# Attention look-up of per-node scores: bf16 one-hot and a three-part bf16 split table in place of fp32 matmuls, with the PSUM layout, DVE readers and link counts that go with it

A Trainium2 kernel in raw Bass, reviewed for correctness before it was run.

## The reference

~~~python
import numpy as np
import jax
import jax.numpy as jnp
def _softmax(x, axis=-1):
    return jax.nn.softmax(x, axis=axis)
def _gelu(x):
    return jax.nn.gelu(x, approximate=True)
def _silu(x):
    return jax.nn.silu(x)
def _sigmoid(x):
    return jax.nn.sigmoid(x)
def _layernorm(x, axis=-1, eps=1e-05):
    m = jnp.mean(x, axis=axis, keepdims=True)
    v = jnp.var(x, axis=axis, keepdims=True)
    return (x - m) / jnp.sqrt(v + eps)
def _scatter_add(tgt, idx, src, axis=0):
    return tgt.at[idx].add(src)
def _segment_sum(src, seg, n):
    return jax.ops.segment_sum(src, seg, n)
kernel_name = 'mk_gnn_preln_d2_gnn_r32_5983df'
def setup_inputs(seed: int=0):
    np.random.seed(seed)
    _w = jnp.asarray
    def _rec_inputs():
        import jax
        import jax.numpy as jnp
        _gk = jax.random.key(seed)
        x = -0.0003713 + 1 * jax.random.normal(jax.random.fold_in(_gk, 1), (3125, 128), jnp.float32)
        src = jax.random.randint(jax.random.fold_in(_gk, 2), (50000,), 0, 3125, jnp.int32)
        dst = jax.random.randint(jax.random.fold_in(_gk, 3), (50000,), 0, 3125, jnp.int32)
        _o = jnp.argsort(dst, stable=True)
        src = src[_o]
        dst = dst[_o]
        edge_attr_4 = jax.random.uniform(jax.random.fold_in(_gk, 11), (50000, 4), jnp.float32, 0.0, 1)
        edge_weight = jax.random.uniform(jax.random.fold_in(_gk, 13), (50000,), jnp.float32, 0.0, 0.999998)
        return (x, src, dst, edge_attr_4, edge_weight)
    x, src, dst, edge_attr_4, edge_weight = _rec_inputs()
    def _L0_gnn_setup():
        import jax, jax.numpy as jnp
        import numpy as np
        N_NODES = 3125
        N_EDGES = 50000
        HIDDEN = 128
        N_ETYPES = 4
        N_STEPS = 4
        def _gru_cell(x, h, W_ih, W_hh, b_ih, b_hh):
            gi = x @ W_ih.T + b_ih
            gh = h @ W_hh.T + b_hh
            ir, iz, inn = jnp.split(gi, 3, axis=1)
            hr, hz, hn = jnp.split(gh, 3, axis=1)
            r = jax.nn.sigmoid(ir + hr)
            z = jax.nn.sigmoid(iz + hz)
            n = jnp.tanh(inn + r * hn)
            return (1.0 - z) * n + z * h
        key = jax.random.key(seed)
        ks = jax.random.split(key, 10)
        s = 1.0 / np.sqrt(HIDDEN)
        node_feat = jax.random.normal(ks[0], (N_NODES, HIDDEN), dtype=jnp.float32)
        edge_index = jax.random.randint(ks[1], (2, N_EDGES), 0, N_NODES)
        edge_feat = jax.random.uniform(ks[2], (N_EDGES, N_ETYPES), dtype=jnp.float32)
        W_edge = jax.random.uniform(ks[3], (N_ETYPES, HIDDEN, HIDDEN), minval=-s, maxval=s, dtype=jnp.float32)
        b_edge = jax.random.uniform(ks[4], (N_ETYPES, HIDDEN), minval=-s, maxval=s, dtype=jnp.float32)
        W_ih = jax.random.uniform(ks[5], (3 * HIDDEN, HIDDEN), minval=-s, maxval=s, dtype=jnp.float32)
        W_hh = jax.random.uniform(ks[6], (3 * HIDDEN, HIDDEN), minval=-s, maxval=s, dtype=jnp.float32)
        b_ih = jax.random.uniform(ks[7], (3 * HIDDEN,), minval=-s, maxval=s, dtype=jnp.float32)
        b_hh = jax.random.uniform(ks[8], (3 * HIDDEN,), minval=-s, maxval=s, dtype=jnp.float32)
        return {'node_feat': node_feat, 'edge_index': edge_index, 'edge_feat': edge_feat, 'W_edge': W_edge, 'b_edge': b_edge, 'W_ih': W_ih, 'W_hh': W_hh, 'b_ih': b_ih, 'b_hh': b_hh}
    _L0_gnn_all = _L0_gnn_setup()
    _L0_gnn_in = {k: v for k, v in _L0_gnn_all.items() if k in ('W_edge', 'b_edge', 'W_ih', 'W_hh', 'b_ih', 'b_hh')}
    del _L0_gnn_all
    def _L1_gnn_setup():
        import jax, jax.numpy as jnp
        import numpy as np
        N_NODES = 50000
        N_EDGES = 25000
        IN_F = 128
        OUT_F = 32
        HEADS = 4
        NEG_SLOPE = 0.2
        EPS = 1e-16
        key = jax.random.key(seed)
        k1, k2, k3, k4, k5 = jax.random.split(key, 5)
        x = jax.random.normal(k1, (N_NODES, IN_F), dtype=jnp.float32)
        edge_index = jax.random.randint(k2, (2, N_EDGES), 0, N_NODES, dtype=jnp.int64)
        edge_weights = jax.random.uniform(k3, (N_EDGES,), dtype=jnp.float32)
        lim_w = 1.0 / np.sqrt(IN_F)
        W = jax.random.uniform(k4, (HEADS, IN_F, OUT_F), dtype=jnp.float32, minval=-lim_w, maxval=lim_w)
        lim_a = np.sqrt(6.0 / (2 * OUT_F + 1))
        a = jax.random.uniform(k5, (HEADS, 2 * OUT_F), dtype=jnp.float32, minval=-lim_a, maxval=lim_a)
        return {'x': x, 'edge_index': edge_index, 'edge_weights': edge_weights, 'W': W, 'a': a}
    _L1_gnn_all = _L1_gnn_setup()
    _L1_gnn_in = {k: v for k, v in _L1_gnn_all.items() if k in ('W', 'a')}
    del _L1_gnn_all
    return {'x': x, 'src': src, 'dst': dst, 'edge_attr_4': edge_attr_4, 'edge_weight': edge_weight, 'L0_gnn_W_edge': _L0_gnn_in['W_edge'], 'L0_gnn_b_edge': _L0_gnn_in['b_edge'], 'L0_gnn_W_ih': _L0_gnn_in['W_ih'], 'L0_gnn_W_hh': _L0_gnn_in['W_hh'], 'L0_gnn_b_ih': _L0_gnn_in['b_ih'], 'L0_gnn_b_hh': _L0_gnn_in['b_hh'], 'L1_gnn_W': _L1_gnn_in['W'], 'L1_gnn_a': _L1_gnn_in['a']}
def reference(x, src, dst, edge_attr_4, edge_weight, L0_gnn_W_edge, L0_gnn_b_edge, L0_gnn_W_ih, L0_gnn_W_hh, L0_gnn_b_ih, L0_gnn_b_hh, L1_gnn_W, L1_gnn_a):
    import jax
    import jax.numpy as jnp
    def _L0_gnn_ref(node_feat, edge_index, edge_feat, W_edge, b_edge, W_ih, W_hh, b_ih, b_hh):
        import jax, jax.numpy as jnp
        import numpy as np
        N_NODES = 3125
        N_EDGES = 50000
        HIDDEN = 128
        N_ETYPES = 4
        N_STEPS = 4
        def _gru_cell(x, h, W_ih, W_hh, b_ih, b_hh):
            gi = x @ W_ih.T + b_ih
            gh = h @ W_hh.T + b_hh
            ir, iz, inn = jnp.split(gi, 3, axis=1)
            hr, hz, hn = jnp.split(gh, 3, axis=1)
            r = jax.nn.sigmoid(ir + hr)
            z = jax.nn.sigmoid(iz + hz)
            n = jnp.tanh(inn + r * hn)
            return (1.0 - z) * n + z * h
        etypes = jnp.argmax(edge_feat, axis=1)
        src, dst = (edge_index[0], edge_index[1])
        N = node_feat.shape[0]
        h = node_feat
        for _ in range(N_STEPS):
            trans = jnp.einsum('nd,tod->tno', h, W_edge) + b_edge[:, None, :]
            msg = trans[etypes, src]
            a = jax.ops.segment_sum(msg, dst, num_segments=N)
            h = _gru_cell(a, h, W_ih, W_hh, b_ih, b_hh)
        return h
    def _L1_gnn_ref(x, edge_index, edge_weights, W, a):
        import jax, jax.numpy as jnp
        import numpy as np
        N_NODES = 50000
        N_EDGES = 25000
        IN_F = 128
        OUT_F = 32
        HEADS = 4
        NEG_SLOPE = 0.2
        EPS = 1e-16
        num_nodes = x.shape[0]
        src, tgt = (edge_index[0], edge_index[1])
        h = jnp.einsum('nf,hfo->nho', x, W)
        a_src, a_tgt = (a[:, :OUT_F], a[:, OUT_F:])
        e_src = jnp.einsum('nho,ho->nh', h, a_src)
        e_tgt = jnp.einsum('nho,ho->nh', h, a_tgt)
        e = jax.nn.leaky_relu(e_src[src] + e_tgt[tgt], NEG_SLOPE)
        e = e * edge_weights[:, None]
        m = jax.ops.segment_max(e, tgt, num_segments=num_nodes)
        exp_e = jnp.exp(e - m[tgt])
        denom = jax.ops.segment_sum(exp_e, tgt, num_segments=num_nodes)
        att = exp_e / (denom[tgt] + EPS)
        weighted = h[src] * att[:, :, None]
        agg = jax.ops.segment_sum(weighted, tgt, num_segments=num_nodes)
        return agg.reshape(num_nodes, HEADS * OUT_F)
    edge_index = jnp.stack([src, dst])
    h = jnp.maximum(_layernorm(x, axis=-1), 0.0)
    x = x + _L0_gnn_ref(h, edge_index, edge_attr_4, L0_gnn_W_edge, L0_gnn_b_edge, L0_gnn_W_ih, L0_gnn_W_hh, L0_gnn_b_ih, L0_gnn_b_hh)
    h = jnp.maximum(_layernorm(x, axis=-1), 0.0)
    x = x + _L1_gnn_ref(h, edge_index, edge_weight, L1_gnn_W, L1_gnn_a)
    return x
_drawn_inputs = setup_inputs
def setup_inputs(seed=0):
    import zlib
    import numpy as np
    out = dict(_drawn_inputs(seed))
    spreads = {}
    factors = {'edge_weight': 3.974, 'L1_gnn_a': 3.433}
    for name, (base, spread) in spreads.items():
        noise = np.random.default_rng([zlib.crc32(name.encode()), seed]).standard_normal(out[name].shape)
        drawn = base * np.exp(spread * noise) if base else spread * noise
        out[name] = jnp.asarray(drawn.astype(out[name].dtype))
    for name, factor in factors.items():
        out[name] = (out[name] * factor).astype(out[name].dtype)
    return out
~~~

## The kernel before

This version passed the check below.

Parts that the change does not touch are left out, as marked.

~~~python
from contextlib import ExitStack
import concourse.bass as bass
from concourse import mybir
fp32 = mybir.dt.float32
bf16 = mybir.dt.bfloat16
i32 = mybir.dt.int32
ALU = mybir.AluOpType
ACT = mybir.ActivationFunctionType
AX = mybir.AxisListType
P = 128
N, E, D = 3125, 50000, 128
TYPES, STEPS = 4, 4
HEADS, OUT_F = 4, 32
SLOPE, LN_EPS, DEN_EPS = 0.2, 1e-5, 1e-16
WIN, BLK = 64, 32
BANK = 512
OWN = BANK - WIN
CHUNKS = -(-N // OWN)
NP = CHUNKS * OWN
NT = -(-NP // P)
ROWS = [min(P, NP - P * t) for t in range(NT)]
NBLK = NP // BLK
NWIN = NP // WIN
NG, HALF = 14, 14
G = 2 * HALF
TILES = NG * G
QT = HALF // 2
PAIRS = HALF // 2
RING = 5
SCORES = HALF * HEADS
R1 = D + HEADS
BIG = 2.0 ** 100
REGS = 16
NQ = TILES // 4
assert NG * G >= -(-E // P) and NQ <= P and NP >= N
class Order:
    def __init__(self, eng, sem):
        self.eng, self.sem, self.n, self.loops = eng, sem, 0, 0
    def mark(self, ins):
        ins.then_inc(self.sem, 1)
        self.n += 1
    def wait(self):
        self.eng.wait_ge(self.sem, self.loops + self.n)
    def link(self, ins):
        self.mark(ins)
        self.wait()
    def enter(self, i, per):
        was = (self.loops, self.n, per)
# ... lines 49 to 54 left out
def gnn_kernel(nc, x, src_t, dst_t, dst_rows, attr_t, ew_t, we_t, be, wih_t, whh_t, bih, bhh, w1, a1, out,
               force_rounds=None):
    ctx = ExitStack()
    with ctx:
        def sb(name, shape, dt=fp32):
            return ctx.enter_context(nc.sbuf_tensor(name, shape, dt))
        def sem(name):
            return ctx.enter_context(nc.semaphore(name))
        tab0 = nc.dram_tensor("tab0", (NP * TYPES, D), fp32, kind="Internal").ap()
        tab1 = nc.dram_tensor("tab1", (NP, D), fp32, kind="Internal").ap()
        tab_s = nc.dram_tensor("tab_s", (NP, HEADS), fp32, kind="Internal").ap()
        tab_t = nc.dram_tensor("tab_t", (NP, HEADS), fp32, kind="Internal").ap()
# ... lines 67 to 95 left out
        start_col = sb("start_col", [1, NWIN], i32)
        zeros = sb("zeros", [P, BANK], bf16)
        eps = sb("eps", [P, 1])
        neg_big = sb("neg_big", [P, 1])
        one = sb("one", [P, 1])
        xs = sb("xs", [P, NT, D])
        nrm = sb("nrm", [P, NT, D])
        stats = sb("stats", [P, NT, 6])
        mv = sb("mv", [P, NT, 2])
        rstd = sb("rstd", [P, NT])
        h_t = sb("h_t", [P, NP])
        agg_t = sb("agg_t", [P, NP])
        spill = sb("spill", [P, CHUNKS, WIN])
        gh = sb("gh", [P, 3, NP])
        over_gh = gh[:, :, :].rearrange("p g n -> p (g n)")
        n_pick, n_wmsg, n_hot_t = PAIRS * HEADS * P // 2, G * D, PAIRS * P
        pick = over_gh[0:2 * SCORES, 0:n_pick].bitcast(bf16).rearrange("p (j f b n) -> p j f b n", j=PAIRS, f=HEADS, b=2)
        wmsg = over_gh[:, n_pick:n_pick + n_wmsg].rearrange("p (k d) -> p k d", d=D)
        hot_t = over_gh[:, n_pick + n_wmsg:n_pick + n_wmsg + n_hot_t].rearrange("p (j e) -> p j e", e=P)
        rz = sb("rz", [P, 3, 2, OWN])
        cand = sb("cand", [P, 2, OWN])
        dlt = sb("dlt", [P, OWN])
        we_s = sb("we_s", [P, TYPES * D])
        be_s = sb("be_s", [P, TYPES * D])
        wih_s = sb("wih_s", [P, 3 * D])
        whh_s = sb("whh_s", [P, 3 * D])
        bih_s = sb("bih_s", [P, 3])
        bhh_s = sb("bhh_s", [P, 3])
        bgh = sb("bgh", [P, 3])
        w1_s = sb("w1_s", [P, D + 2 * HEADS])
        a_s = sb("a_s", [P, 2, HEADS, OUT_F])
        wa = sb("wa", [P, 2, HEADS, OUT_F])
        stage = [sb(f"stage{h}", [P, HALF], i32) for h in range(2)]
        msg = sb("msg", [P, G, D])
        srow = sb("srow", [P, G, HEADS])
        hot = sb("hot", [P, G, WIN])
        neg = sb("neg", [P, G, WIN], bf16)
        rel_w = sb("rel_w", [P, G])
        tabst = sb("tabst", [P, 3, TYPES * D])
        scr = sb("scr", [P, HALF, HEADS])
        lgt = sb("lgt", [P, HALF, HEADS])
        logits = sb("logits", [P, TILES, HEADS])
        etg = sb("etg", [P, HALF, HEADS])
        parts = sb("parts", [P, 3, SCORES], bf16)
        part12_t = sb("part12_t", [2 * SCORES, P], bf16)
        part3_t = sb("part3_t", [SCORES, P], bf16)
        ex = sb("ex", [P, G, HEADS])
        pmax = sb("pmax", [P, PAIRS, HEADS])
        m_acc = sb("m_acc", [P, NBLK * HEADS])
        d_acc = sb("d_acc", [P, NBLK * HEADS])
        look_a = sb("look_a", [P, NBLK, HEADS])
        look_b = sb("look_b", [P, NBLK, HEADS])
        t32 = sb("t32", [BLK, NBLK, HEADS])
        sh = sb("sh", [BLK, 3, NBLK, HEADS])
        den = sb("den", [P, NT, HEADS])
        ps = ctx.enter_context(nc.psum_tensor("ps", [P, 8, BANK], fp32))
        acc = ps[:, :, :].rearrange("p b c -> p (b c)")
        hot_ps = ps[:, 7, 0:n_hot_t // 2].bitcast(bf16).rearrange("p (j e) -> p j e", e=P)
        etg_ps = ps[:, RING, 0:SCORES]
        part_ps = ps[:, RING + 1, 0:P].bitcast(bf16).rearrange("p (b e) -> p b e", e=P)
        max_ps = ps[:, 7, 0:SCORES]
        den_ps = ps[:, 7, SCORES:SCORES + PAIRS * HEADS]
        s_ld_e, s_ld_x, s_ld_w = sem("s_ld_e"), sem("s_ld_x"), sem("s_ld_w")
        s_pool = sem("s_pool")
        s_const = sem("s_const")
        s_dve = sem("s_dve")
        s_win, s_winb, s_flag = sem("s_win"), sem("s_winb"), sem("s_flag")
        s_xt, s_var, s_sd, s_nrm, s_nt, s_relu = (sem(f"s_{n}") for n in ("xt", "var", "sd", "nrm", "nt", "relu"))
        s_xadd = sem("s_xadd")
        s_h = sem("s_h")
        s_tp, s_tf = sem("s_tp"), sem("s_tf")
        s_tw = [sem(f"s_tw{i}") for i in range(3)]
        s_gh, s_ghf = sem("s_gh"), sem("s_ghf")
        s_arr = [sem(f"s_arr{q}") for q in range(4)]
        s_idx = [sem(f"s_idx{h}") for h in range(2)]
        s_hot = [sem(f"s_hot{h}") for h in range(2)]
        s_used = [sem(f"s_used{h}") for h in range(2)]
        s_sum, s_ev, s_agg = sem("s_sum"), sem("s_ev"), sem("s_agg")
        s_gi, s_pre, s_sig, s_npre, s_tanh = (sem(f"s_{n}") for n in ("gi", "pre", "sig", "npre", "tanh"))
        s_lp, s_lf = sem("s_lp"), sem("s_lf")
# ... lines 176 to 182 left out
        def chunk_of(t):
            return (P * t + ROWS[t] - 1) // OWN
        def rounds_loop(eng, rounds, body):
            if rounds == 1:
                body(0)
            else:
                with eng.Fori(0, rounds, 1) as w:
                    body(w)
        def places(eng, table, g, h, top):
            loaded = nc.values_load_multi_w_load_instructions(
                table[0:1, bass.ds(g * 2 + h, 1), :].rearrange("p a b -> p (a b)"), engines=[eng.engine],
                min_val=0, max_val=top)[1]
            return loaded[0:HALF]
        def either(eng, program, order=None):
            eng.wait_ge(s_flag, 1)
            before = order.n if order else 0
            if force_rounds:
                return program(force_rounds)
            flag = eng.value_load(narrow[0:1, 0:1], min_val=0, max_val=1)
            with eng.If(flag):
# ... lines 203 to 233 left out
        def _(sp):
# ... lines 235 to 259 left out
            for i in range(3):
                sp.wait_ge(s_lw[i], 48 * tab_uses[i])
            sp.dma_start(t32[:], tab_t.rearrange("(c p) h -> p c h", p=BLK)).then_inc(s_t32, 16)
            sp.wait_ge(s_fin, NT - 1)
            sp.dma_start(out[0:full * P, :].rearrange("(t p) d -> p t d", p=P), nrm[:, 0:full, :]).then_inc(s_out, 16)
# ... lines 265 to 268 left out
        def _(pool):
# ... lines 270 to 275 left out
            pool.affine_select(out=ident[:], in_=ident[:], compare_op=ALU.not_equal, fill=1.0, base=0,
                               pattern=[[-1, P]], channel_multiplier=1).then_inc(s_pool, 1)
            def wait_on(sem, value):
                value = pool.snap(value)
                pool.keepalive_nop([pool.lower_val_access(value)])
                pool.wait_ge(s_pool, 5)
                pool.wait_ge(sem, value)
            def gathers(n, table, to):
                for h in range(2):
                    wait_on(s_idx[h], n + 1)
# ... lines 286 to 302 left out
        def _(act):
# ... lines 304 to 315 left out
            def program(rounds):
# ... lines 317 to 338 left out
                def start(n_hot, n, h):
# ... lines 340 to 342 left out
                    act.wait_ge(s_otp, n + 1)
                    act.activation(hot_t[:], hot_ps, ACT.Identity, scale=1 / BIG, bias=one[:, 0:1]).then_inc(s_ot, 1)
                def max_start(g, h, w):
                    start((g + STEPS * NG) * rounds + w + 1, (g * 2 + h) * rounds + w, h)
                def max_finish(g, h, w):
                    act.wait_ge(s_ltp, (g * 2 + h) * rounds + w + 1)
                    act.activation(part12_t[:], part_ps[0:2 * SCORES, 0, :], ACT.Copy)
                    act.activation(part3_t[:], part_ps[0:SCORES, 1, :], ACT.Copy).then_inc(s_lt, 1)
                def sum_start(g, h, w):
                    start((g + (STEPS + 1) * NG) * rounds + w + 1, 2 * NG * rounds + (g * 2 + h) * rounds + w, h)
                def sum_finish(g, h, w):
                    act.wait_ge(s_shift, (g * 2 + h) * rounds + w + 1)
                    act.activation(ex[:, h * HALF:(h + 1) * HALF, :], lgt[:], ACT.Exp).then_inc(s_ex, 1)
                skewed(nc.scalar, rounds, max_start, lambda g, h, w: None, max_finish)
                skewed(nc.scalar, rounds, sum_start, lambda g, h, w: None, sum_finish)
# ... lines 358 to 362 left out
        def _(pe):
# ... lines 364 to 382 left out
            def close_sums():
                for c in range(CHUNKS):
                    mm(ps[:, c, :], zeros[:, 0:P], zeros[:], start=False, stop=True).then_inc(s_sum, 1)
            def program(rounds):
                def columns(g, h, w):
# ... lines 388 to 395 left out
                def add_half(n, g, h):
                    def one(w):
# ... lines 398 to 401 left out
                        for k in range(HALF):
                            slot = h * HALF + k
                            last = mm(acc[:, bass.ds(cols[k], WIN)], msg[:, slot, 0:D], hot[:, slot, :], start=False, stop=False)
                        last.then_inc(s_used[h], 1)
                    rounds_loop(nc.tensor, rounds, one)
                with nc.tensor.Fori(0, STEPS, 1) as st:
                    for t in range(NT):
                        pe.wait_ge(s_h, st * CHUNKS + chunk_of(t) + 1)
                        if t >= 2:
                            pe.wait_ge(s_tf, st * NT + t - 1)
                        mm(ps[0:ROWS[t], 6 + t % 2, :], h_t[:, P * t:P * t + ROWS[t]], we_s[:],
                           start=True, stop=True).then_inc(s_tp, 1)
                    for m in range(3 * CHUNKS):
                        g, c = m % 3, m // 3
                        if m >= 6:
                            pe.wait_ge(s_ghf, st * (3 * CHUNKS) + m - 5)
                        mm(ps[:, m % 6, 0:OWN], whh_s[:, D * g:D * (g + 1)], h_t[:, OWN * c:OWN * (c + 1)],
                           start=True, stop=True).then_inc(s_gh, 1)
                    pe.wait_ge(s_ghf, (st + 1) * (3 * CHUNKS))
                    pe.wait_ge(s_tf, (st + 1) * NT)
# ... lines 422 to 427 left out
                    for c in range(CHUNKS):
# ... lines 429 to 432 left out
                        for g in range(3):
                            last = mm(ps[:, 3 * (c % 2) + g, 0:OWN], wih_s[:, D * g:D * (g + 1)],
                                      agg_t[:, OWN * c:OWN * (c + 1)], start=True, stop=True)
                        last.then_inc(s_gi, 1)
                norm(1)
                for t in range(NT):
                    pe.wait_ge(s_relu, NT + t + 1)
                    if t >= 2:
                        pe.wait_ge(s_lf, t - 1)
                    mm(ps[0:ROWS[t], t % 2, 0:R1 + HEADS], h_t[:, P * t:P * t + ROWS[t]], w1_s[:],
                       start=True, stop=True).then_inc(s_lp, 1)
                pe.wait_ge(s_lf, NT)
                def start(n, g, h, w, at):
                    where = node_places(g, h, w)
                    pe.wait_ge(s_neg, n + 1)
                    for j in range(PAIRS):
                        s0 = h * HALF + 2 * j
                        last = nc.tensor.transpose(hot_ps[:, j, :], neg[:, s0:s0 + 2, :].rearrange("p a b -> p (a b)"),
                                                   ident4[:, 0, :])
                    last.then_inc(s_otp, 1)
                    pe.wait_ge(s_ot, n + 1)
                    for k in range(HALF):
                        flat = (look_a, look_b)[k % 2][:, :, :].rearrange("p c f -> p (c f)")
                        last = mm(at[:, k * HEADS:(k + 1) * HEADS], hot_t[:, k // 2, :],
                                  flat[:, bass.ds(where[k], HEADS)], start=True, stop=True)
                    last.then_inc(s_lk, 1)
                def max_start(g, h, w):
                    start((g * 2 + h) * rounds + w, g, h, w, etg_ps)
                def max_finish(g, h, w):
                    have = pe.snap((g * 2 + h) * rounds + w + 1)
                    pe.wait_ge(s_look, 1)
                    pe.wait_ge(s_lgt, have)
                    nc.tensor.transpose(part_ps[0:2 * SCORES, 0, :], parts[:, 0:2, :].rearrange("p a b -> p (a b)"), ident4[:, 0, :])
                    nc.tensor.transpose(part_ps[0:SCORES, 1, :], parts[:, 2, :], ident4[:, 0, :]).then_inc(s_ltp, 1)
                def max_work(g, h, w):
                    n = (g * 2 + h) * rounds + w
                    pe.wait_ge(s_lt, n + 1)
                    for j in range(PAIRS):
                        bank = ps[:, j % RING, :]
                        if j >= RING:
                            pe.wait_ge(s_bcf, n * PAIRS + j - RING + 1)
                        s0 = h * HALF + 2 * j
                        mm(bank, neg[:, s0:s0 + 2, :].rearrange("p a b -> p (a b)"),
                           ident4[:].rearrange("p a b -> p (a b)"), start=True, stop=False)
                        for hd in range(HEADS):
                            at = bank[:, P * hd:P * (hd + 1)]
                            rows = pick[:, j, hd, :, :].rearrange("p a b -> p (a b)")
                            mm(at, rows, part12_t[:], start=False, stop=False)
                            last = mm(at, rows[0:SCORES, :], part3_t[:], start=False, stop=(hd == HEADS - 1))
                        last.then_inc(s_bc, 1)
                pe.wait_ge(s_look, 1)
                skewed(nc.tensor, rounds, max_start, max_work, max_finish)
                pe.wait_ge(s_look, 2)
                open_sums()
                def sum_start(g, h, w):
                    start(2 * NG * rounds + (g * 2 + h) * rounds + w, g, h, w, max_ps)
                def sum_finish(g, h, w):
                    pe.wait_ge(s_ex, (g * 2 + h) * rounds + w + 1)
                    for k in range(HALF):
                        slot = h * HALF + k
                        lo = WIN * (k % 2)
                        last = mm(den_ps[lo:lo + WIN, HEADS * (k // 2):HEADS * (k // 2 + 1)], hot[:, slot, :], ex[:, slot, :],
                                  start=True, stop=True)
                    last.then_inc(s_den, 1)
                def sum_work(g, h, w):
                    cols = columns(g, h, w)
                    pe.wait_ge(s_wm, (g * 2 + h) * rounds + w + 1)
                    for k in range(HALF):
                        slot = h * HALF + k
                        last = mm(acc[:, bass.ds(cols[k], WIN)], wmsg[:, slot, :], hot[:, slot, :], start=False, stop=False)
                    last.then_inc(s_used[h], 1)
                skewed(nc.tensor, rounds, sum_start, sum_work, sum_finish)
                close_sums()
# ... lines 506 to 517 left out
            for q in range(4):
                last = mm(ps[:, 0, NQ * q:NQ * (q + 1)], win_f[:, q:q + 1].to_broadcast([NQ, P]),
                          ident[0:NQ, 0:NQ], start=True, stop=True)
            last.then_inc(s_winb, 1)
            nc.tensor.transpose(ps[0:1, 1, 0:NQ], over[:, 4:5], ident[0:NQ, 0:NQ]).then_inc(s_winb, 1)
            norm(0)
            either(pe, program)
        @block.vector
        def _(dve):
# ... lines 527 to 529 left out
            def norm(n):
                for t in range(NT):
                    if n:
                        dve.wait_ge(s_xt, t + 1)
                        tt(xs[0:ROWS[t], t, :], xs[0:ROWS[t], t, :], ps[0:ROWS[t], t % 4, 0:P], ALU.add).then_inc(s_xadd, 1)
                        dve.wait_ge(s_xadd, t + 1)
                    nc.vector.bn_stats(stats[:, t, :], xs[:, t, :]).then_inc(s_dve, 1)
                    order.n += 1
                order.wait()
                for t in range(NT):
                    last = nc.vector.bn_aggr(mv[:, t, :], stats[:, t, :])
                last.then_inc(s_var, 1)
                dve.wait_ge(s_sd, n + 1)
                link(nc.vector.reciprocal(rstd[:], rstd[:]))
                for t in range(NT):
                    ts(nrm[:, t, :], xs[:, t, :], mv[:, t, 0:1], rstd[:, t:t + 1], ALU.subtract, ALU.mult).then_inc(s_nrm, 1)
            def overlaps(st):
                dve.wait_ge(s_ev, (st + 1) * CHUNKS)
                for c in range(1, CHUNKS):
                    tt(agg_t[:, OWN * c:OWN * c + WIN], agg_t[:, OWN * c:OWN * c + WIN], spill[:, c - 1, :],
                       ALU.add).then_inc(s_agg, 1)
            def program(rounds):
                def acc_places(g, h, w):
# ... lines 553 to 567 left out
                def stage_idx(n, g, h, idx):
                    cp(stage[h][:], idx[:, bass.ds(g * G + h * HALF, HALF)]).then_inc(s_idx[h], 1)
                extra = 0 if rounds == 1 else 1
                with nc.vector.Fori(0, STEPS, 1) as st:
                    step = order.enter(st, extra * 2 * NG * rounds + 3 * CHUNKS)
                    for t in range(NT):
                        dve.wait_ge(s_tp, st * NT + t + 1)
                        if t >= 3:
                            dve.wait_ge(s_tw[t % 3], st * (16 * tab_uses[t % 3]) + 16 * (t // 3))
                        tt(tabst[0:ROWS[t], t % 3, :], ps[0:ROWS[t], 6 + t % 2, :], be_s[0:ROWS[t], :], ALU.add).then_inc(s_tf, 1)
                    with nc.vector.Fori(0, NG, 1) as g:
                        it = order.enter(g, extra * 2 * rounds)
                        for h in range(2):
# ... lines 581 to 583 left out
                            def one(w):
                                was = order.enter(w, extra)
                                free_half(n, h, w)
                                build_hot(n, g, h, w)
# ... lines 588 to 591 left out
                    for i in range(CHUNKS + 2):
                        if i < CHUNKS:
# ... lines 594 to 597 left out
                            for g in range(2):
                                last = tt(rz[:, c % 3, g, :], ps[:, 3 * (c % 2) + g, 0:OWN], gh[:, g, OWN * c:OWN * (c + 1)], ALU.add)
                            last.then_inc(s_pre, 1)
                        if 1 <= i <= CHUNKS:
                            c = i - 1
                            dve.wait_ge(s_sig, st * CHUNKS + c + 1)
                            if c >= 2:
                                dve.wait_ge(s_h, (st + 1) * CHUNKS + c - 1)
                            link(tt(cand[:, c % 2, :], rz[:, c % 3, 0, :], gh[:, 2, OWN * c:OWN * (c + 1)], ALU.mult))
                            tt(cand[:, c % 2, :], cand[:, c % 2, :], ps[:, 3 * (c % 2) + 2, 0:OWN], ALU.add).then_inc(s_npre, 1)
                        if i >= 2:
                            c = i - 2
                            own = slice(OWN * c, OWN * (c + 1))
                            dve.wait_ge(s_tanh, st * CHUNKS + c + 1)
                            if c >= 1:
                                dve.wait_ge(s_h, (st + 1) * CHUNKS + c)
                            link(tt(dlt[:], h_t[:, own], cand[:, c % 2, :], ALU.subtract))
                            link(tt(dlt[:], dlt[:], rz[:, c % 3, 1, :], ALU.mult))
                            tt(h_t[:, own], cand[:, c % 2, :], dlt[:], ALU.add).then_inc(s_h, 1)
                    order.leave(step, STEPS)
                for h in range(2):
                    free_half(STEPS * NG, h, 0)
                    stage_idx(STEPS * NG, 0, h, src_i)
                norm(1)
                def place():
                    for table, p0 in ((look_a, 0), (look_b, 2 * BLK)):
                        cp(table[p0:p0 + BLK, :, :], t32[:])
                        last = cp(table[p0 + BLK:p0 + 2 * BLK, 0:NBLK - 1, :], t32[:, 1:NBLK, :])
                    return last
                def merge(table, op):
                    v = table[:].rearrange("p (c f) -> p c f", f=HEADS)
                    for q in range(3):
                        mark(cp(sh[:, q, :, :], v[BLK * (q + 1):BLK * (q + 2), :, :]))
                    order.wait()
                    link(tt(t32[:], v[0:BLK, :, :], sh[:, 1, :, :], op))
                    link(tt(t32[:, 1:, :], t32[:, 1:, :], sh[:, 0, 0:NBLK - 1, :], op))
                    link(tt(t32[:, 1:, :], t32[:, 1:, :], sh[:, 2, 0:NBLK - 1, :], op))
                first, second = (ident[0:2 * SCORES, SCORES * i:SCORES * (i + 1)].rearrange("p (j b f) -> p j b f", b=2, f=HEADS)
                                 for i in range(2))
                for b in range(2):
                    for j in range(PAIRS):
                        last = tt(pick[:, j, :, b, :], first[:, j, b, :].unsqueeze(2).to_broadcast([2 * SCORES, HEADS, WIN]),
                                  second[:, j, b, :].unsqueeze(2).to_broadcast([2 * SCORES, HEADS, WIN]), ALU.add)
                mark(last)
                dve.wait_ge(s_t32, 16)
                place().then_inc(s_look, 1)
                def logits_of(to, g, h, target):
                    link(tt(scr[:], target, srow[:, h * HALF:(h + 1) * HALF, :], ALU.add))
                    link(stt(lgt[:], scr[:], SLOPE, scr[:], ALU.mult, ALU.max))
                    return tt(to, lgt[:], ew[:, bass.ds(g * G + h * HALF, HALF)].unsqueeze(2).to_broadcast([P, HALF, HEADS]), ALU.mult)
                def stored(g, h):
                    return logits[:, bass.ds(g * G + h * HALF, HALF), :]
                def scatter(table, part, where, j, op):
                    order.wait()
                    for b in range(2):
                        lo = WIN * b
                        at = table[lo:lo + WIN, bass.ds(where[2 * j + b], HEADS)]
                        last = tt(at, at, part[lo:lo + WIN, :], op)
                    mark(last)
                def max_start(g, h, w):
                    build_hot(g + STEPS * NG, g, h, w)
                def next_rows(g, h, n):
                    stage_idx(n + 1, g + 1, h, src_i)
                def max_finish(g, h, w):
                    n = (g * 2 + h) * rounds + w
                    for q in (2 * h, 2 * h + 1):
                        dve.wait_ge(s_arr[q], (g + STEPS * NG + 1) * (16 * QT))
                    dve.wait_ge(s_lk, n + 1)
                    target = etg_ps.rearrange("p (k f) -> p k f", f=HEADS)
                    if rounds > 1:
                        mark(tt(etg[:], etg[:], target, ALU.add))
                    link(logits_of(lgt[:], g, h, target))
                    flat = lgt[:].rearrange("p k f -> p (k f)")
                    rest = scr[:].rearrange("p k f -> p (k f)")
                    if rounds == 1:
                        cp(stored(g, h), lgt[:])
                    link(cp(parts[:, 0, :], flat))
                    link(tt(rest, flat, parts[:, 0, :], ALU.subtract))
                    link(cp(parts[:, 1, :], rest))
                    tt(parts[:, 2, :], rest, parts[:, 1, :], ALU.subtract).then_inc(s_lgt, 1)
                    if rounds == 1:
                        next_rows(g, h, g + STEPS * NG)
                def max_half(g, h):
                    order.wait()
                    link(logits_of(lgt[:], g, h, etg[:]))
                    mark(cp(stored(g, h), lgt[:]))
                    link(nc.vector.memset(etg[:], 0.0))
                    next_rows(g, h, g + STEPS * NG)
                def max_work(g, h, w):
                    n = (g * 2 + h) * rounds + w
                    where = acc_places(g, h, w)
                    for j in range(PAIRS + 1):
                        if j < PAIRS:
                            dve.wait_ge(s_bc, n * PAIRS + j + 1)
                            nc.vector.tensor_reduce(pmax[:, j, :], ps[:, j % RING, :].rearrange("p (f e) -> p f e", e=P),
                                                    AX.X, ALU.max).then_inc(s_bcf, 1)
                        if j >= 1:
                            dve.wait_ge(s_bcf, n * PAIRS + j)
                            scatter(m_acc, pmax[:, j - 1, :], where, j - 1, ALU.max)
                def sweep(start, work, finish, per, per_half=None, per_end=0):
                    if rounds > 1:
                        with nc.vector.Fori(0, NG, 1) as g:
# ... lines 700 to 709 left out
                            order.leave(it, NG)
                        return
                    start(0, 0, 0)
                    finish(0, 0, 0)
                    with nc.vector.Fori(0, NG - 1, 1) as g:
                        it = order.enter(g, 2 * per)
                        start(g, 1, 0)
                        work(g, 0, 0)
                        finish(g, 1, 0)
                        start(g + 1, 0, 0)
                        work(g, 1, 0)
                        finish(g + 1, 0, 0)
                        order.leave(it, NG - 1)
                    start(NG - 1, 1, 0)
                    work(NG - 1, 0, 0)
                    finish(NG - 1, 1, 0)
                    work(NG - 1, 1, 0)
                links = extra + (1 if rounds > 1 else 0)
                sweep(max_start, max_work, max_finish, links + 6 + PAIRS, max_half, 5)
                order.wait()
                merge(m_acc, ALU.max)
                place().then_inc(s_look, 1)
                def sum_start(g, h, w):
                    free_half(g + STEPS * NG, h, w)
                    build_hot(g + (STEPS + 1) * NG, g, h, w)
                def sum_finish(g, h, w):
                    n = (g * 2 + h) * rounds + w
                    where = acc_places(g, h, w)
                    dve.wait_ge(s_lk, 2 * NG * rounds + n + 1)
                    link(tt(lgt[:], stored(g, h), max_ps.rearrange("p (k f) -> p k f", f=HEADS), ALU.subtract))
                    ts(lgt[:], lgt[:], 0.0, None, ALU.min).then_inc(s_shift, 1)
                    dve.wait_ge(s_den, n + 1)
                    for j in range(PAIRS):
                        scatter(d_acc, den_ps[:, HEADS * j:HEADS * (j + 1)], where, j, ALU.add)
                def sum_work(g, h, w):
                    n = (g * 2 + h) * rounds + w
                    sl = slice(h * HALF, (h + 1) * HALF)
                    for q in (2 * h, 2 * h + 1):
                        dve.wait_ge(s_arr[q], (g + (STEPS + 1) * NG + 1) * (16 * QT))
                    dve.wait_ge(s_ex, n + 1)
                    tt(wmsg[:, sl, :].rearrange("p k (f o) -> p k f o", o=OUT_F), msg[:, sl, :].rearrange("p k (f o) -> p k f o", o=OUT_F),
                       ex[:, sl, :].unsqueeze(3).to_broadcast([P, HALF, HEADS, OUT_F]), ALU.mult).then_inc(s_wm, 1)
                    if rounds == 1:
                        next_rows(g, h, g + (STEPS + 1) * NG)
                def sum_half(g, h):
                    next_rows(g, h, g + (STEPS + 1) * NG)
                sweep(sum_start, sum_work, sum_finish, extra + 1 + PAIRS, sum_half)
                order.wait()
                merge(d_acc, ALU.add)
                per = P // BLK
                for q in range(per):
                    have = len(range(q, NBLK, per))
                    mark(cp(den[BLK * q:BLK * (q + 1), 0:have, :], t32[:, q::per, :]))
                order.wait()
                link(ts(den[:], den[:], DEN_EPS, None, ALU.add))
                link(nc.vector.reciprocal(den[:], den[:]))
                overlaps(STEPS)
                for t in range(NT):
                    r = ROWS[t]
                    dve.wait_ge(s_xt, NT + t + 1)
                    link(tt(nrm[0:r, t, :].rearrange("p (f o) -> p f o", o=OUT_F),
                            ps[0:r, t % 4, 0:P].rearrange("p (f o) -> p f o", o=OUT_F),
                            den[0:r, t, :].unsqueeze(2).to_broadcast([r, HEADS, OUT_F]), ALU.mult))
                    tt(nrm[0:r, t, :], nrm[0:r, t, :], xs[0:r, t, :], ALU.add).then_inc(s_fin, 1)
            mark(nc.vector.memset(xs[:, NT - 1, :], 0.0))
            order.wait()
            nc.vector.memset(eps[:], LN_EPS).then_inc(s_const, 1)
            nc.vector.memset(neg_big[:], -BIG)
            nc.vector.memset(one[:], 1.0)
            nc.vector.memset(etg[:], 0.0)
            nc.vector.memset(col_tab[:], 0)
            link(nc.vector.memset(blk_tab[:], 0))
            nc.vector.memset(zeros[:], 0.0)
            nc.vector.memset(look_a[:], 0.0)
            nc.vector.memset(look_b[:], 0.0)
            nc.vector.memset(d_acc[:], 0.0)
            nc.vector.memset(den[:], 1.0)
            nc.vector.memset(m_acc[:], -BIG)
            nc.vector.memset(over[:], 0.0).then_inc(s_used[0], 1)
            nc.vector.memset(scr[:, 0, 0:1], 0.0).then_inc(s_used[1], 1)
            dve.wait_ge(s_pool, 5)
            for k in range(4):
                cp(ident4[:, k, :], ident[:])
            cp(start_f[:], start_i[:])
            mark(cp(iota[:], iota_i[:]))
            order.wait()
            nc.vector.memset(scr[:, 0, 1:2], 0.0).then_inc(s_const, 1)
            dve.wait_ge(s_ld_e, 96)
            link(cp(rows_f[:], rows_i[:]))
            mark(nc.vector.tensor_reduce(dmax[:], rows_f[:], AX.X, ALU.max))
            link(nc.vector.tensor_reduce(dmin[:], rows_f[:], AX.X, ALU.min))
            link(cp(win_i[:], dmin[:]))
            link(ts(win_i[:], win_i[:], 5, None, ALU.arith_shift_right))
            mark(cp(win_f[:], win_i[:]))
            order.wait()
            link(stt(over[:, 0:4], win_f[:], -float(BLK), dmax[:], ALU.mult, ALU.add))
            nc.vector.tensor_reduce(over[:, 4:5], over[:, 0:4], AX.X, ALU.max).then_inc(s_win, 1)
            mark(cp(dst_f[:], dst_i[:]))
            mark(cp(src_f[:], src_i[:, 0:TILES]))
# ... lines 809 to 833 left out
            for k in range(2):
                mark(tt(wa[:, k, :, :], w1v, a_s[:, k, :, :], ALU.mult))
            order.wait()
            for k in range(2):
                mark(nc.vector.tensor_reduce(w1_s[:, D + HEADS * k:D + HEADS * (k + 1)], wa[:, k, :, :], AX.X, ALU.add))
            order.wait()
            dve.wait_ge(s_ld_x, 32)
            norm(0)
# ... lines 842 to 845 left out
_INS = ["x", "src_t", "dst_t", "dst_rows", "attr_t", "ew_t", "we_t", "be", "wih_t", "whh_t", "bih", "bhh", "w1", "a1"]
def kernel(x, src, dst, edge_attr_4, edge_weight, L0_gnn_W_edge, L0_gnn_b_edge, L0_gnn_W_ih, L0_gnn_W_hh,
# ... lines 848 to 877 left out
    for name in _INS:
        a = np.ascontiguousarray(data[name])
        arrays[f"in_{name}"] = a
        args.append(nc.dram_tensor(f"in_{name}", a.shape, mybir.dt.from_np(a.dtype), kind="ExternalInput").ap())
    args.append(nc.dram_tensor("out_0", (N, D), fp32, kind="ExternalOutput").ap())
# ... lines 883 to 886 left out
~~~

## The change

The look-up of target scores and of segment maxima multiplies a transposed one-hot by a small node table, and in fp32 this matmul is slow. The change makes the one-hot bf16, which is exact for 0 and 1, and stores each table value as three bf16 parts that add up to the fp32 value. One bf16 matmul per slot then returns twelve columns, and a DVE `tensor_reduce` adds the three parts into `look`. The PSUM regions, the table build in `place()` and the per-iteration link counts are adjusted to match.

~~~diff
--- before.py
+++ after.py
@@ -110,9 +110,9 @@
         over_gh = gh[:, :, :].rearrange("p g n -> p (g n)")
         n_pick, n_wmsg, n_hot_t = PAIRS * HEADS * P // 2, G * D, PAIRS * P
         pick = over_gh[0:2 * SCORES, 0:n_pick].bitcast(bf16).rearrange("p (j f b n) -> p j f b n", j=PAIRS, f=HEADS, b=2)
         wmsg = over_gh[:, n_pick:n_pick + n_wmsg].rearrange("p (k d) -> p k d", d=D)
-        hot_t = over_gh[:, n_pick + n_wmsg:n_pick + n_wmsg + n_hot_t].rearrange("p (j e) -> p j e", e=P)
+        hot_t = over_gh[:, n_pick + n_wmsg:n_pick + n_wmsg + n_hot_t // 2].bitcast(bf16).rearrange("p (j e) -> p j e", e=P)
         rz = sb("rz", [P, 3, 2, OWN])
         cand = sb("cand", [P, 2, OWN])
         dlt = sb("dlt", [P, OWN])
         we_s = sb("we_s", [P, TYPES * D])
@@ -134,28 +134,31 @@
         tabst = sb("tabst", [P, 3, TYPES * D])
         scr = sb("scr", [P, HALF, HEADS])
         lgt = sb("lgt", [P, HALF, HEADS])
         logits = sb("logits", [P, TILES, HEADS])
+        look = sb("look", [P, HALF, HEADS])
         etg = sb("etg", [P, HALF, HEADS])
         parts = sb("parts", [P, 3, SCORES], bf16)
         part12_t = sb("part12_t", [2 * SCORES, P], bf16)
         part3_t = sb("part3_t", [SCORES, P], bf16)
         ex = sb("ex", [P, G, HEADS])
         pmax = sb("pmax", [P, PAIRS, HEADS])
         m_acc = sb("m_acc", [P, NBLK * HEADS])
         d_acc = sb("d_acc", [P, NBLK * HEADS])
-        look_a = sb("look_a", [P, NBLK, HEADS])
-        look_b = sb("look_b", [P, NBLK, HEADS])
+        look_a = sb("look_a", [P, 3, NBLK * HEADS], bf16)
+        look_b = sb("look_b", [P, 3, NBLK * HEADS], bf16)
+        t_part = sb("t_part", [BLK, 3, NBLK * HEADS], bf16)
+        t_rest = sb("t_rest", [BLK, NBLK * HEADS])
         t32 = sb("t32", [BLK, NBLK, HEADS])
         sh = sb("sh", [BLK, 3, NBLK, HEADS])
         den = sb("den", [P, NT, HEADS])
         ps = ctx.enter_context(nc.psum_tensor("ps", [P, 8, BANK], fp32))
         acc = ps[:, :, :].rearrange("p b c -> p (b c)")
         hot_ps = ps[:, 7, 0:n_hot_t // 2].bitcast(bf16).rearrange("p (j e) -> p j e", e=P)
-        etg_ps = ps[:, RING, 0:SCORES]
+        etg_ps = ps[:, RING, 0:3 * SCORES]
         part_ps = ps[:, RING + 1, 0:P].bitcast(bf16).rearrange("p (b e) -> p b e", e=P)
-        max_ps = ps[:, 7, 0:SCORES]
-        den_ps = ps[:, 7, SCORES:SCORES + PAIRS * HEADS]
+        max_ps = ps[:, 7, 0:3 * SCORES]
+        den_ps = ps[:, 7, 3 * SCORES:3 * SCORES + PAIRS * HEADS]
         s_ld_e, s_ld_x, s_ld_w = sem("s_ld_e"), sem("s_ld_x"), sem("s_ld_w")
         s_pool = sem("s_pool")
         s_const = sem("s_const")
         s_dve = sem("s_dve")
@@ -451,11 +454,10 @@
                                                    ident4[:, 0, :])
                     last.then_inc(s_otp, 1)
                     pe.wait_ge(s_ot, n + 1)
                     for k in range(HALF):
-                        flat = (look_a, look_b)[k % 2][:, :, :].rearrange("p c f -> p (c f)")
-                        last = mm(at[:, k * HEADS:(k + 1) * HEADS], hot_t[:, k // 2, :],
-                                  flat[:, bass.ds(where[k], HEADS)], start=True, stop=True)
+                        last = mm(at[:, k * 3 * HEADS:(k + 1) * 3 * HEADS], hot_t[:, k // 2, :],
+                                  (look_a, look_b)[k % 2][:, :, bass.ds(where[k], HEADS)], start=True, stop=True)
                     last.then_inc(s_lk, 1)
                 def max_start(g, h, w):
                     start((g * 2 + h) * rounds + w, g, h, w, etg_ps)
                 def max_finish(g, h, w):
@@ -619,12 +621,22 @@
                     free_half(STEPS * NG, h, 0)
                     stage_idx(STEPS * NG, 0, h, src_i)
                 norm(1)
                 def place():
+                    flat = t32[:].rearrange("p c f -> p (c f)")
+                    split(t_part, flat, t_rest[:])
+                    order.wait()
                     for table, p0 in ((look_a, 0), (look_b, 2 * BLK)):
-                        cp(table[p0:p0 + BLK, :, :], t32[:])
-                        last = cp(table[p0 + BLK:p0 + 2 * BLK, 0:NBLK - 1, :], t32[:, 1:NBLK, :])
+                        cp(table[p0:p0 + BLK, :, :], t_part[:])
+                        last = cp(table[p0 + BLK:p0 + 2 * BLK, :, 0:(NBLK - 1) * HEADS], t_part[:, :, HEADS:])
                     return last
+                def split(into, value, rest):
+                    link(cp(into[:, 0, :], value))
+                    link(tt(rest, value, into[:, 0, :], ALU.subtract))
+                    link(cp(into[:, 1, :], rest))
+                    mark(tt(into[:, 2, :], rest, into[:, 1, :], ALU.subtract))
+                def looked_up(at):
+                    return nc.vector.tensor_reduce(look[:], at.rearrange("p (k a f) -> p k f a", a=3, f=HEADS), AX.X, ALU.add)
                 def merge(table, op):
                     v = table[:].rearrange("p (c f) -> p c f", f=HEADS)
                     for q in range(3):
                         mark(cp(sh[:, q, :, :], v[BLK * (q + 1):BLK * (q + 2), :, :]))
@@ -662,16 +674,15 @@
                     n = (g * 2 + h) * rounds + w
                     for q in (2 * h, 2 * h + 1):
                         dve.wait_ge(s_arr[q], (g + STEPS * NG + 1) * (16 * QT))
                     dve.wait_ge(s_lk, n + 1)
-                    target = etg_ps.rearrange("p (k f) -> p k f", f=HEADS)
+                    link(looked_up(etg_ps))
                     if rounds > 1:
-                        mark(tt(etg[:], etg[:], target, ALU.add))
-                    link(logits_of(lgt[:], g, h, target))
-                    flat = lgt[:].rearrange("p k f -> p (k f)")
-                    rest = scr[:].rearrange("p k f -> p (k f)")
+                        mark(tt(etg[:], etg[:], look[:], ALU.add))
+                    link(logits_of(lgt[:], g, h, look[:]))
                     if rounds == 1:
                         cp(stored(g, h), lgt[:])
+                    flat, rest = (v[:].rearrange("p k f -> p (k f)") for v in (lgt, scr))
                     link(cp(parts[:, 0, :], flat))
                     link(tt(rest, flat, parts[:, 0, :], ALU.subtract))
                     link(cp(parts[:, 1, :], rest))
                     tt(parts[:, 2, :], rest, parts[:, 1, :], ALU.subtract).then_inc(s_lgt, 1)
@@ -724,9 +735,9 @@
                     work(NG - 1, 0, 0)
                     finish(NG - 1, 1, 0)
                     work(NG - 1, 1, 0)
                 links = extra + (1 if rounds > 1 else 0)
-                sweep(max_start, max_work, max_finish, links + 6 + PAIRS, max_half, 5)
+                sweep(max_start, max_work, max_finish, links + 7 + PAIRS, max_half, 5)
                 order.wait()
                 merge(m_acc, ALU.max)
                 place().then_inc(s_look, 1)
                 def sum_start(g, h, w):
@@ -735,9 +746,10 @@
                 def sum_finish(g, h, w):
                     n = (g * 2 + h) * rounds + w
                     where = acc_places(g, h, w)
                     dve.wait_ge(s_lk, 2 * NG * rounds + n + 1)
-                    link(tt(lgt[:], stored(g, h), max_ps.rearrange("p (k f) -> p k f", f=HEADS), ALU.subtract))
+                    link(looked_up(max_ps))
+                    link(tt(lgt[:], stored(g, h), look[:], ALU.subtract))
                     ts(lgt[:], lgt[:], 0.0, None, ALU.min).then_inc(s_shift, 1)
                     dve.wait_ge(s_den, n + 1)
                     for j in range(PAIRS):
                         scatter(d_acc, den_ps[:, HEADS * j:HEADS * (j + 1)], where, j, ALU.add)
@@ -752,9 +764,9 @@
                     if rounds == 1:
                         next_rows(g, h, g + (STEPS + 1) * NG)
                 def sum_half(g, h):
                     next_rows(g, h, g + (STEPS + 1) * NG)
-                sweep(sum_start, sum_work, sum_finish, extra + 1 + PAIRS, sum_half)
+                sweep(sum_start, sum_work, sum_finish, extra + 2 + PAIRS, sum_half)
                 order.wait()
                 merge(d_acc, ALU.add)
                 per = P // BLK
                 for q in range(per):
~~~

## The check

The check is the build for the chip, then a run in the instruction-level simulator with its race detector on. The run must end, and the outputs must be finite and agree with the reference within bounds. The ways it can end:

A. it passes
B. a data race: two accesses to the same memory (SBUF, PSUM or DRAM) that nothing orders, a PSUM bank conflict among them
C. a semaphore race: a wait that different increments can meet, or an increment or clear that is not ordered with a wait and can change what the wait sees
D. deadlock or hang: instructions wait on each other for ever, whether the build finds the cycle, the simulator stops, or the run times out
E. NaN or inf turns up in an output or on the way
F. wrong values: finite, but they differ from the reference by more than the check allows
G. a read of memory that was never written or still holds another tile's data, or an access out of bounds
H. the build refuses the kernel: no space, an operand or instruction that the hardware rules do not allow, or a check of the builder such as low-precision accumulation
I. the chip stops the program with an error

## The review, before the run

Constants: HALF=14, PAIRS=7, SCORES=56, NBLK=98, RING=5, CHUNKS=7.

**Link counts (most likely place for a hang or race).** With rounds == 1, `max_finish` marks `looked_up` 1, `logits_of` with its outer link 3, and three `parts` links, which is 7. `max_work` adds PAIRS scatter marks. This matches `links + 7 + PAIRS`. With rounds > 1 the `etg` mark is covered by the extra 1 in `links`, and `max_half` is still 5. `sum_finish` marks `looked_up`, the subtract and 7 scatters, which matches `extra + 2 + PAIRS`. The four marks of `split` sit in `place()`, outside any loop. The pipelined `sweep` body runs two finishes and two works, so `2 * per` holds.

**PSUM layout.** `etg_ps` is bank 5, columns 0:168. The max ring uses banks 0–4 and `part_ps` is bank 6, so nothing overlaps. In bank 7, `max_ps` takes 0:168 and `den_ps` 168:196. Both lie over `hot_ps`, as before.
- PE writes `max_ps` only after `pe.wait_ge(s_ot, n + 1)`, when ACT has read `hot_ps`.
- `den_ps` is written after `s_ex`, which follows `s_shift`, which follows the linked DVE read of `max_ps`.
- The next transposes wait on `s_neg`, which ACT raises after waiting for `s_hot[h]`, which DVE raises after its `den_ps` reads.
- All look-up matmuls are start/stop singles, so a cleared written-bit harms no open group. The accumulators are in banks 0–6.

**`etg_ps` reuse.** `link(looked_up(etg_ps))` finishes before the next `build_hot` raises `s_hot[h]`, ACT raises `s_neg` only after waiting for that, and PE needs `s_neg` before it writes bank 5 again.

**`look`.** DVE writes and reads it. The write is linked before `logits_of` or the subtract, and those readers are linked or marked before the next write.

**Tables.** PE waits for `s_look`, raised on the last copy of an in-order engine. The second `place()` runs after DVE has waited for every `s_lk` of the max sweep, so PE has finished reading. `split` links each part before the next step, and `order.wait()` precedes the copies out of `t_part`. The unused half of each table and the last shifted block stay zero from the memset.

**`hot_t`.** 448 fp32 words become 896 bf16 values, [P, 7, 128], inside `gh` (5824 of 9408 words). ACT rewrites it only after the next `s_otp`, which PE issues after its earlier matmuls.

**Indexing.** The moving operand `[:, :, bass.ds(where[k], HEADS)]` is [128, 3, 4]. Output columns run k·12 + a·4 + f, which matches `"p (k a f) -> p k f a"`. 14·12 = 168, so the reduce reads only written columns. The dynamic offset has the same range over 392 columns as before.

**Numerics.** Three 8-bit significands cover fp32's 24 bits, and adding them in order restores the value. The empty-node value −2^100 is exact in bf16 with zero remainders, and 0 × −2^100 is finite. `hot_t` is exactly 0 or 1, from −2^100 · 2^−100 + 1 and 0 + 1. `ts(..., 0.0, None, ALU.min)` still clamps before Exp.

**Engine rules.** The matmul operands are both bf16 with fp32 PSUM output. DVE writes bf16 only to SBUF. Each `split` subtract has both inputs starting at partition 0. Mixed fp32/bf16 `tt` and bf16 output are already used for `parts`.

**Least trusted.** Two build questions remain. SBUF grows by 2·784 (tables) + 224 + 2352 + 1568 = 5712 bytes per partition. The visible tensors take about 171 KB before the change, and the omitted ones perhaps 30 KB. That gives about 207 KB against the roughly 213 KB (208 KiB) that the Trainium skill's SBUF page calls usable, so it is close but probably fits. The other is the matmul with a three-dimensional moving operand and a flat [P, 12] output. The element counts agree, and the hardware takes element steps along the partition, so it should be accepted.

Chances: A 80%, B 3%, C 1%, D 2%, E 1%, F 3%, G 1%, H 8%, I 1%.

Forecast: A

## The result

The version passed the check.

## Which parts matter

Each of these was run through the same check:

- the change without its part at lines 114 to 114 (from `hot_t = over_gh[:, n_pick + n_wmsg:n_pick + n_wmsg + n_hot_t].rearrang`) of the kernel before: was refused by the build ("AssertionError: matmul: lhsT has dtype dt.float32 and rhs dt.bfloat16; when either input is float32 or float32r both must have the same dtype (the compiler back end fails NEFF generation with NCC_IBIR034 "Mixing of 32-bit and non-32-bit Matmult inputs not supported"); tensor_copy one operand into a tile of the other's dtype /   line 486, in program: skewed(nc.tensor, rounds, max_start, max_work, max_finish) /   line 222, in skewed: start(0, 0, 0)")
- the change without its part at lines 154 to 457 (from `etg_ps = ps[:, RING, 0:SCORES]`) of the kernel before: was refused by the build ("ValueError: Cannot solve for k in group ["k", "a", "f"]. input_dims = [["p"], ["k", "a", "f"]], input_shape = [128, 56], assignments = {"a": 3, "f": 4} /   line 740, in program: sweep(max_start, max_work, max_finish, links + 7 + PAIRS, max_half, 5) /   line 725, in sweep: finish(0, 0, 0)")

## Why

**What the left-out runs decide.** Two parts of the change cannot be dropped alone.
- With `hot_t` left in fp32, the build stops: "matmul: lhsT has dtype dt.float32 and rhs dt.bfloat16". The narrow one-hot and the narrow tables must come together.
- With the PSUM regions and the look-up matmul left as before, the build stops: "Cannot solve for k in group ["k", "a", "f"]" with input shape [128, 56]. `looked_up` needs 14 · 3 · 4 = 168 columns.

Both slips show at the build, so neither gives wrong values. The explanations below rest on the code and on the pass of the whole version.

**Numbers.** `split` takes a bf16 part, subtracts it and repeats. The first two parts remove about 8 bits each from a 24-bit significand, so the third holds what is left, apart from very small values. `hot_t` is 0 or 1: `scale=1 / BIG, bias=one[:, 0:1]` turns −2^100 into 0 and 0 into 1. Each output column therefore carries one table part, and `tensor_reduce` adds three of them. A table of one bf16 part would have kept only about 8 bits of each score and each maximum (not run). Unfilled maxima are −2^100, exact in bf16, and 0 times that is 0.

**Column order.** The matmul writes columns `k * 3 * HEADS` to `(k + 1) * 3 * HEADS` from a [128, 3, 4] operand, so a column is 12k + 4a + f. The reader's `"p (k a f) -> p k f a"` names the same order and sums over a. Swapping a and f on one side would keep the shapes legal and mix heads (not run).

**Bank 5.** PE writes `etg_ps`; DVE reads it under `dve.wait_ge(s_lk, n + 1)` and `link(looked_up(etg_ps))`. PE's next look-up first passes `pe.wait_ge(s_neg, n + 1)`, and DVE starts the next half only after the linked read. The ring `j % RING` uses banks 0 to 4, and `part_ps` is in bank 6.

**Bank 7.** Three tensors share it.
- `hot_ps` is read by ACT before `max_ps` is written, through `pe.wait_ge(s_ot, n + 1)`.
- `max_ps` is read by DVE before `den_ps` is written, through `s_shift` and `s_ex`.
- The next transposes wait for `s_neg`, which ACT raises after waiting for `s_hot[h]`, and DVE raises `s_hot[h]` after its scatters in program order.

Every matmul here is `start=True, stop=True`, and the open sums are in banks 0 to 6, so clearing the written-bits hurts no open group. The new start of `den_ps`, 3 · 56 = 168, keeps the two regions apart. The semaphore order alone would also have separated them (the old start was not run alone).

**Counts.** In `max_finish` one link is new: 1 + 3 + 3 = 7, plus 7 scatters, which is `links + 7 + PAIRS` for one round. For more rounds the `etg` mark and the one that `extra` stands for, which lies in lines left out, make 16, and `links` is then 2. In `sum_finish` there are 2 links and 7 scatters. A count left at the old value would put `Order`'s wait target out of step with the semaphore from trip to trip. Whether the builder would catch that lies in lines left out, and it was not run.

**Table rebuild.** `place()` runs twice. Before the second run DVE has met the last `s_lk` of the max sweep, so PE has finished with the old tables. `order.wait()` after `split` makes `t_part` complete before the copies.

**Not settled.** The code chooses at run time between `rounds == 1` and more rounds. Nothing shown says which branch the checked data took, so the other branch rests on the counting above. Nothing shown gives the change in speed.

## On a chip

The DVE reads and PE writes in banks 5 and 7 are kept apart by semaphores in the code; the Trainium skill's PSUM page says that overlapping accesses from two engines in one bank and quadrant raise an error on the chip. Nothing shown says how the chip's PE treats very small bf16 third parts, or how near the chip's error against the reference would be to the bounds.

## The review in hindsight

The forecast was right. The deciding steps were the counts and the bank-7 chain. The link tally "`looked_up` 1, `logits_of` with its outer link 3, and three `parts` links, which is 7" matches the code, and so does "`looked_up`, the subtract and 7 scatters" for the sum sweep. The order `hot_ps`, `max_ps`, `den_ps` was tied to `s_ot`, `s_shift`, `s_ex` and `s_neg`, which orders the users of that bank. The column order of writer and reader was also compared directly.

Its two named doubts, SBUF space and the matmul with a three-dimensional moving operand, were settled by the passing build. The space estimate of about 207 KB depended on a guess of 30 KB for tensors left out above, and the review marked it as a guess.

One small weakness is in the numerics. "Three 8-bit significands cover fp32's 24 bits, and adding them in order restores the value" is stated without the exception for very small values, where a third part can fall below bf16's range. The pass shows that this did not matter here.

## What to carry to other kernels

When an fp32 look-up by one-hot matmul becomes a bf16 one with a split table, change both matmul operands, the output region and its reader together: with either part left out above, the build refused the kernel. Compare the writer's column formula with the reader's rearrange index by index. Recount the marks per loop trip whenever a linked instruction is added, and for a PSUM bank shared by several tensors name the semaphore between each pair of users.
